# Graph edge convolution with max aggregation, residual and layer normalisation

A Trainium2 kernel in raw Bass, and a series of changes to it. Each change is traced through the code, then its result is given.

The kernel gathers node rows for each edge, runs a two-layer network on every edge, takes the maximum of the messages per destination node, adds the residual and normalises. A flag read from `in_order` chooses between a windowed branch, which handles `2 * GE` edges per step over NI steps, and an `Else` branch that merges edges one at a time. Pool gathers rows with indirect DMAs into `xs` before it reads that flag; in the windowed branch it gathers into `xb`, PE multiplies, ACT evacuates and builds one-hot rows, and DVE scans the running maximum; picked steps get their rows by one-hot matmuls in place of a gather. Each buffer is handed over by a semaphore: `rows_in` and `wide_in` count landed gathers by 16, and `hid_sb`, `run_ready`, `turn_ps` and `rows_sb` count steps between engines. SP streams window keys, resets and tables through NS = 4 slots.

## The inputs

The reference program's inputs, by name, type and shape:

~~~text
x: float32 [6250, 64]
src: int32 [200000]
dst: int32 [200000]
L0_gnn_gamma: float32 [64]
L0_gnn_beta: float32 [64]
L0_gnn_W1: float32 [128, 128]
L0_gnn_b1: float32 [128]
L0_gnn_W2: float32 [128, 64]
L0_gnn_b2: float32 [64]
~~~

## The kernel

This version passes the check below. Parts that the changes do not touch are left out, as marked.

~~~python
import concourse.bass as bass
import concourse.mybir as mybir
import numpy as np
from contextlib import ExitStack
def edge_conv_program(nc, x, src, dst, gamma, beta, W1, b1, W2, b2, out):
    f32, i32, bf16 = mybir.dt.float32, mybir.dt.int32, mybir.dt.bfloat16
    ALU, ACT, AX = mybir.AluOpType, mybir.ActivationFunctionType, mybir.AxisListType
    P = 128
    N, C = x.shape
    E = src.shape[0]
    HID = W1.shape[1]
    C1 = C + 1
    TG = 4
    GE = TG * P
    WI = 2
    WE = WI * GE
    SL = 42
    NPC = 3
    SR = SL * NPC
    WB = 7
    NI = -(-E // (2 * WE)) * WI
    NW = -(-(NI // WI) // WB) * WB
    NI = NW * WI
    S = NW * WE
    BASE = (0, E - S)
    TILES = S // P
    SB = 112
    NB = TILES // SB
    PN, TN = P, -(-N // P)
    LR = N - (PN - 1) * TN
    XG = -(-TN // TG)
    TH = -(-TN // 2)
    AG = -(-TH // TG)
    AU = 2 * AG - (TN % 2 if TH % TG == 1 else 0)
    AS = 4
    NOH = 14
    AHEAD = 5
    PICKED = 28
    REST = 8
    NX = 12
    NXB = 8
    NS = 4
    LB = NW - WB
    GROUPS = [(w, w + WB) for w in range(0, LB, WB)] + [(LB, NW - 2), (NW - 2, NW - 1), (NW - 1, NW)]
    ROWS = 64 + SL
    SCALE = -(2.0 ** 112)
    EPS = 1e-5
    FAR = 1.0e6
    GT = -(-E // P)
    ND = 6
    assert C == 64 and HID == P and S <= E < 2 * S and TILES == NB * SB and 0 < LR < TN and PN * TN <= N + SL and TN == 2 * TH - 1 and NW <= P
    assert E - S >= 1 and 2 * S - E >= GE and SB % TG == 0
    total = PICKED * TN
    picked, fill, tiles = [], [], 0
    for k in range(NI):
        if tiles == (len(picked) + 1) * TN:
            picked.append(k + 1)
        want = total * max(k - 1, 0) // (NI - REST) - tiles
        fill.append(max(0, min(want, 9, (len(picked) + 1) * TN - tiles, total - tiles)))
        tiles += fill[k]
# ... lines 61 to 63 left out
    LAST = NI - 3
    first_step = [0] + [k + 1 for k in picked]
    assert len(picked) == PICKED and tiles == total and picked[-1] < LAST and GROUPS[-3][1] * WI + 2 == NI - 2
    assert all(ahead[k] - NOH <= sum(fill[0:k]) for k in range(NI + 1)) and all(fill[k] == 0 for k in range(2))
    def wide_rows(k):
        return k in gathered and gathered.index(k) >= NX
    def wide_slot(i):
        return (i + NX // 2) % NXB
    taken = [k for k in range(NI) if not wide_rows(k)]
    def sides(k):
        return 1 if k == 0 else 2
    def landed(g):
        return 16 * TG * sides(gathered[g])
    def wide_landed(i):
        return 16 * TG * 2 * (i // NXB + 1)
    keys_dram = nc.dram_tensor("keys_dram", [NW, 2 * WE], bf16, kind="Internal").ap()
    reset_dram = nc.dram_tensor("reset_dram", [NW, 2 * WE], bf16, kind="Internal").ap()
    a_dram = nc.dram_tensor("a_dram", [N + SL, NPC, HID], bf16, kind="Internal").ap()
    b_dram = nc.dram_tensor("b_dram", [P * TN, HID], f32, kind="Internal").ap()
    xp_dram = nc.dram_tensor("xp_dram", [N + SL, C], f32, kind="Internal").ap()
    ctx = ExitStack()
    with ctx:
        def sb(name, shape, dt=f32):
            return ctx.enter_context(nc.sbuf_tensor(name, shape, dt))
        def pb(name, shape, dt=f32):
            return ctx.enter_context(nc.psum_tensor(name, shape, dt))
        def sem(name):
            return ctx.enter_context(nc.semaphore(name))
# ... lines 92 to 144 left out
        bias2 = sb("bias2", [ROWS, WB, C])
        y = sb("y", [ROWS, WB, C])
        norm = sb("norm", [ROWS, 5, WB])
        best = sb("best", [P, 1 + N])
        pair_ix = sb("pair_ix", [P, 2], i32)
        dst_row = sb("dst_row", [1, P], i32)
        col_row = sb("col_row", [1, P], i32)
        msg = sb("msg", [C1, P])
        acc = sb("acc", [P, C1])
        xblk = sb("xblk", [P, C])
        cen_sq = sb("cen_sq", [P, C])
        nrm = sb("nrm", [P, 5])
        yblk = sb("yblk", [P, C])
        src_tv = src_t[:, :].rearrange("p (h b e) -> p h b e", h=2, b=NB)
        src_b = src_t[0:PN, 0:2 * GE]
        xn = late[:, :].rearrange("p (t c) -> p t c", c=C)
        xn_v = late[:, :].rearrange("p (q a) -> p q a", q=TH)
        xf = late[0:C, 0:2 * P]
        node_key = best[0:PN, 0:GE].bitcast(bf16)
        xg = best[:, GE:3 * GE].rearrange("p (u e) -> p u e", u=2)
        onehot = best[0:SR, 3 * GE:5 * GE].bitcast(bf16).rearrange("p (u h e) -> p u h e", u=2, h=2)
        pick = best[:, 5 * GE:5 * GE + 2 * TG * 2 * SL].rearrange("p (u n s) -> p u n s", u=2, s=SL)
        xp = best[:, 7 * GE:9 * GE].rearrange("p (h e) -> p h e", h=2)
# ... lines 168 to 174 left out
            [a_slots[:, g, 0:TG * 2 * HID].rearrange("p (t h c) -> p t h c", t=TG, h=2) for g in (3, 0, 1, 2)] + [xb[:, NX // 2, :, :, :]]
        pair = xs[:, 0, 0, :, :]
        down = best[0:NW, 7 * GE:7 * GE + WE + 1].bitcast(bf16).rearrange("p (h e) -> p h e", h=2)
        a_rows = a_st[:, :, :, :, :, :].rearrange("p s t h w c -> p s (t h) (w c)")
        keys = hid[0:NW, 0, :, :].rearrange("p h e -> p (h e)").bitcast(bf16).rearrange("p (h e) -> p h e", h=2)
        reset = hid[0:NW, 1, :, :].rearrange("p h e -> p (h e)").bitcast(bf16).rearrange("p (h e) -> p h e", h=2)
        step = step_t[0:NW, :, :]
        sums = step_t[:, :, :].rearrange("p h e -> p (h e)")[0:ROWS, 0:WB * C].rearrange("p (w c) -> p w c", c=C)
        res, cen = part[:, :], part_sq[:, :]
        xt = best[:, 0:TH * PN]
        xt_v = xt.rearrange("p (q e) -> p q e", e=PN)
        fold = best[:, TH * PN:TH * PN + P]
        stat = best[:, TH * PN + P:TH * PN + P + 16]
        squares = kb[:, :, :].rearrange("p s e -> p (s e)").bitcast(f32)[:, 0:TH * PN]
        src_f = rb[:, :, :].rearrange("p s e -> p (s e)").bitcast(f32)[0:SB, 0:2 * NB * P]\
            .rearrange("p (h b e) -> p h b e", h=2, b=NB)
        last_r = best[0:NW, 8 * GE:8 * GE + 2 * WE].rearrange("p (h e) -> p h e", h=2)
        ps_x = pb("ps_x", [P, GE])
        ps_h = pb("ps_h", [HID, 2, GE])
# ... lines 194 to 211 left out
        X_PARTS = [(0, 3 * TG), (3 * TG, TH)]
        SRC_GROUPS = [(1, 3), (3, 5), (5, NB)]
        LAST_GROUPS = [(i, h) for i in range(WI) for h in range(2)]
# ... lines 215 to 244 left out
        oh_ready, segment_ps = sem("oh_ready"), sem("segment_ps")
        distance, onehot_ready, pick_ready = sem("distance"), sem("onehot_ready"), sem("pick_ready")
        x_ps, x_sb = sem("x_ps"), sem("x_sb")
        hid_ps, hid_sb = sem("hid_ps"), sem("hid_sb")
        msg_ps, turn_ps, run_ready = sem("msg_ps"), sem("turn_ps"), sem("run_ready")
        rows_sb = sem("rows_sb")
        acc_ps, added = sem("acc_ps"), sem("added")
        end_step, end_sq, end_std, xwin_used = sem("end_step"), sem("end_sq"), sem("end_std"), sem("xwin_used")
        y_ready, y_out, tail_out = sem("y_ready"), sem("y_out"), sem("tail_out")
        g_in, g_pair_in, g_x_ps, g_x_sb = sem("g_in"), sem("g_pair_in"), sem("g_x_ps"), sem("g_x_sb")
        g_hid_ps, g_hid_sb, g_msg_ps, g_msg = sem("g_hid_ps"), sem("g_hid_sb"), sem("g_msg_ps"), sem("g_msg")
        g_col, g_merged, g_block, g_acc_ps, g_acc_sb = sem("g_col"), sem("g_merged"), sem("g_block"), sem("g_acc_ps"), sem("g_acc_sb")
        g_step, g_sq, g_std, g_x_in, g_y, g_out = sem("g_step"), sem("g_sq"), sem("g_std"), sem("g_x_in"), sem("g_y"), sem("g_out")
        block = ctx.enter_context(nc.Block())
        def overlapped(ap, start, rows_, width, stride):
            return bass.AP(tensor=ap.tensor, offset=start, ap=[[stride, rows_], [1, width]])
        def unit_tiles(u):
            return min(TG, (TN + 1 - u % 2) // 2 - u // 2 * TG)
        def node_blocks(eng, body):
            with eng.Fori(0, N // P) as b:
                body(b, b * P)
            if N % P:
                body(N // P, N - P)
        def edge_tiles(eng, body):
            with eng.Fori(0, E // P) as i:
                body(i, i * P)
            if E % P:
                body(E // P, E - P)
        @block.sync
        def _(sp):
# ... lines 275 to 279 left out
            for n, (q0, q1) in enumerate(X_PARTS):
# ... lines 281 to 283 left out
                for p0, p1 in ((0, 112), (112, PN - 1)):
                    sp.dma_start(xn[p0:p1, t0:t1, :], nodes[p0:p1, t0:t1, :]).then_inc(x_in[n], 16)
                sp.dma_start(xn[PN - 1:PN, t0:min(t1, LR), :], rest[:, t0:min(t1, LR), :]).then_inc(x_in[n], 16)
            sp.wait_ge(pads_ready, 2)
# ... lines 288 to 296 left out
            def load_src(m):
                if m > 0:
                    sp.wait_ge(node_key_ready, m)
                for h in range(2):
                    e0 = BASE[h] + picked[m] * GE
                    sp.dma_start(src_b[:, h * GE:(h + 1) * GE],
                                 src[e0:e0 + GE].rearrange("(a e) -> a e", a=1).to_broadcast([PN, GE])).then_inc(src_b_in, 16)
# ... lines 304 to 312 left out
            def load_keys(w):
                s = w % NS
                sp.dma_start(kb[0:SR, s, :], keys_dram[w:w + 1, :].to_broadcast([SR, 2 * WE])).then_inc(key_in[s], 16)
            def load_resets(w):
                s = w % NS
                pair = bass.AP(tensor=reset_dram.tensor, offset=w * 2 * WE, ap=[[WE, 2], [0, C], [1, WE]])
                sp.dma_start(rb[:, s, :], pair).then_inc(rst_in[s], 16)
# ... lines 320 to 342 left out
            def starts(ap, last):
                _, firsts = nc.values_load_multi_w_load_instructions(
                    ap, engines=[mybir.EngineType.SP], min_val=0, max_val=last,
                    skip_runtime_bounds_check_because="in_order is set only where every start lies in 0..last")
                return firsts
            def load_table(w):
                s = w % NS
                firsts = starts(first_a[0:1, :, w], N)
                for h in range(2):
                    sp.dma_start(aw[:, s, h, :], a_dram[bass.ds(firsts[h], SL), :, :].rearrange("n w c -> (n w) c")).then_inc(aw_in[s], 16)
            def load_window(w):
                load_keys(w)
                load_table(w)
                load_resets(w)
            def load_nodes(b):
                if b > 0:
                    sp.wait_ge(xwin_used, b)
                for h in range(2):
                    firsts = starts(first_o[0:1, h, b * WB:(b + 1) * WB], N)
                    for p in range(WB):
                        sp.dma_start(xwin[h * 64:h * 64 + SL, p, :], xp_dram[bass.ds(firsts[p], SL), :]).then_inc(xwin_in, 16)
# ... lines 364 to 371 left out
            with sp.If(windowed == 1):
# ... lines 373 to 397 left out
                sp.wait_ge(y_out, 32 * LB)
                sp.wait_ge(tail_out, 16 * WB)
            with sp.Else():
                sp.wait_ge(xp_out, 16)
# ... lines 402 to 405 left out
                for s in range(AS):
                    sp.wait_ge(a_out[s], 32 * len(range(s, AG, AS)))
                def node_block(b, first):
                    sp.wait_ge(g_step, b * 6 + 2)
                    sp.dma_start(xblk[:, :], x[bass.ds(first, P), :]).then_inc(g_x_in, 16)
                    sp.wait_ge(g_y, b + 1)
                    sp.dma_start(out[bass.ds(first, P), :], yblk[:, :]).then_inc(g_out, 16)
                node_blocks(sp, node_block)
                sp.wait_ge(g_out, 16 + 16 * -(-N // P))
        @block.gpsimd
        def _(pool):
            pool.memset(ident[:, :], 0.0).then_inc(consts_ready, 1)
            pool.wait_ge(consts_ready, 1)
            pool.affine_select(out=ident[:, :], in_=ident[:, :], compare_op=ALU.not_equal, fill=1.0, base=0,
                               pattern=[[-1, P]], channel_multiplier=1).then_inc(consts_ready, 1)
            pool.iota(slot_row[:, :], pattern=[[1, SL]], base=1, channel_multiplier=0,
                      allow_small_or_imprecise_dtypes=True).then_inc(consts_ready, 1)
            pool.iota(slot_rep[:, :], pattern=[[1, SL], [0, NPC]], base=1, channel_multiplier=0,
                      allow_small_or_imprecise_dtypes=True).then_inc(consts_ready, 1)
            pool.iota(part_col[:, :], pattern=[[0, 1]], base=0, channel_multiplier=1,
                      allow_small_or_imprecise_dtypes=True).then_inc(consts_ready, 1)
            def gather(g):
                k = gathered[g]
                b, q = divmod(k * TG, SB)
                for t in range(TG):
                    for h in range(sides(k)):
                        pool.indirect_dma_start(xs[:, g, t, h, :], None, x[:, :],
                                                bass.IndirectOffsetOnAxis(ap=src_ix[:, b, q + t, h:h + 1], axis=0))\
                            .then_inc(rows_in[g], 16)
            def gather_wide(i):
                k = gathered[NX + i]
                u = wide_slot(i)
                if i == 0:
                    pool.wait_ge(b_first, 32)
                    pool.wait_ge(b_out, 32 * (AG - 1))
                if i >= NXB:
                    pool.wait_ge(wide_ps, i - NXB + 1)
                elif i >= NXB - NX // 2:
                    pool.wait_ge(x_ps, 2 * u + 2)
                b, q = divmod(k * TG, SB)
                for t in range(TG):
                    for h in range(2):
                        pool.indirect_dma_start(xb[:, u, t, h, :], None, b_dram[:, :],
                                                bass.IndirectOffsetOnAxis(ap=src_ix[:, b, q + t, h:h + 1], axis=0))\
                            .then_inc(wide_in[u], 16)
            pool.wait_ge(src_ix_ready, 2)
            for g in range(NX):
                gather(g)
            pool.wait_ge(flag_ready, 1)
            windowed = pool.value_load(in_order[0:1, 0:1], min_val=0, max_val=1)
            with pool.If(windowed == 1):
                pool.wait_ge(src_ix_ready, 5)
                for i in range(len(gathered) - NX):
                    gather_wide(i)
                def scatter(p):
                    pool.indirect_dma_start(out[:, :], bass.IndirectOffsetOnAxis(ap=tail_ix[0:ROWS, p:p + 1], axis=0),
                                            y[:, p, :], None, bounds_check=N - 1, oob_is_err=False).then_inc(tail_out, 16)
                pool.wait_ge(tail_ready, 1)
                pool.wait_ge(y_ready, LB // WB + 1)
                pool.wait_ge(y_out, 32 * LB)
                for p in range(WB - 2):
                    scatter(p)
                for p in range(WB - 2, WB):
                    pool.wait_ge(y_ready, len(GROUPS) - WB + p + 1)
                    scatter(p)
            with pool.Else():
                for u in range(NX):
                    pool.wait_ge(rows_in[u], landed(u))
                def edge_tile(i, first):
                    loaded = pool.to_reg(i * 48 + 48)
                    pool.wait_ge(src_ix_ready, 2)
                    pool.wait_ge(g_in, loaded)
                    for side in range(2):
                        pool.indirect_dma_start(pair[:, side, :], None, x[:, :],
                                                bass.IndirectOffsetOnAxis(ap=pair_ix[:, side:side + 1], axis=0)).then_inc(g_pair_in, 16)
                edge_tiles(pool, edge_tile)
        @block.scalar
        def _(act):
# ... lines 484 to 509 left out
            def x_hi_piece(g):
                t0, t1 = g * TG, min(TN, g * TG + TG)
                act.activation(xtab[0:PN, t0:t1, 0, :], xn[0:PN, t0:t1, :], ACT.Copy).then_inc(x_hi, 1)
# ... lines 513 to 517 left out
            def split_hi(u):
                n = unit_tiles(u)
                act.wait_ge(a_ps, u // 2 + 1)
                if u >= 2 * AS and u % 2 == 0:
                    act.wait_ge(a_out[u // 2 % AS], 32 * (u // (2 * AS)))
                act.activation(a_st[0:PN, u // 2 % AS, 0:n, u % 2, 0, :],
                               ps_a[u % 4][0:PN, 0:n * HID].rearrange("p (t c) -> p t c", c=HID), ACT.Copy).then_inc(a_hi, 1)
            def split_mid(u):
                n = unit_tiles(u)
                act.wait_ge(a_rest, u + 1)
                act.activation(a_st[0:PN, u // 2 % AS, 0:n, u % 2, 1, :],
                               ps_a[u % 4][0:PN, 0:n * HID].rearrange("p (t c) -> p t c", c=HID), ACT.Copy).then_inc(a_mid, 1)
# ... lines 530 to 546 left out
            def last_piece(n, i, h):
                act.wait_ge(last_ps, n + 1)
                act.activation(last_v[:, :, :, i, h], last_keys_ps.rearrange("p (t w) -> p t w", w=NW), ACT.Copy).then_inc(last_ready, 1)
            def node_keys(m):
                act.wait_ge(src_b_in, 32 * m + 32)
                if m > 0:
                    act.wait_ge(node_ps, m)
                act.activation(node_key, src_b, ACT.Identity, bias=node0[0:PN, :]).then_inc(node_key_ready, 1)
            def window_onehot(k):
                w, i = divmod(k, WI)
                s = w % NS
                if i == 0:
                    act.wait_ge(key_in[s], 16 * (w // NS + 1))
                act.activation(onehot[:, k % 2, :, :],
                               kb[0:SR, s, :].rearrange("p (h e) -> p h e", h=2)[:, :, i * GE:(i + 1) * GE],
                               ACT.Abs, bias=minus_key[0:SR, :]).then_inc(distance, 1)
                act.wait_ge(distance, k + 1)
                act.activation(onehot[:, k % 2, :, :], onehot[:, k % 2, :, :], ACT.Relu, bias=ones[0:SR, 0:1],
                               scale=-1.0).then_inc(onehot_ready, 1)
# ... lines 566 to 572 left out
            act.wait_ge(weights_ready, 2)
            act.wait_ge(flag_ready, 1)
            windowed = act.value_load(in_order[0:1, 0:1], min_val=0, max_val=1)
            with act.If(windowed == 1):
                def x_mid_piece(g):
                    t0, t1 = g * TG, min(TN, g * TG + TG)
                    act.wait_ge(x_rest, g + 1)
                    act.activation(xtab[0:PN, t0:t1, 1, :], xn[0:PN, t0:t1, :], ACT.Copy).then_inc(x_mid, 1)
                def norm_square(n, c0, c1):
                    act.wait_ge(end_step, n * ND + 4)
                    if n > 0:
                        act.wait_ge(y_out, 32 * WB * min(n, LB // WB))
                    act.activation(y[:, c0:c1, :], bias2[:, c0:c1, :], ACT.Square).then_inc(end_sq, 1)
                def norm_std(n, c0, c1):
                    act.wait_ge(end_step, n * ND + 5)
                    act.activation(norm[:, 3, c0:c1], norm[:, 2, c0:c1], ACT.Sqrt, bias=eps_col[0:ROWS, :], scale=1.0 / C).then_inc(end_std, 1)
                def take_x(k):
                    act.wait_ge(x_ps, gathered.index(k) + 1)
                    act.activation(xg[:, k % 2, :], ps_x[:, :], ACT.Copy).then_inc(x_sb, 1)
                def take_picked(k):
                    act.wait_ge(segment_ps, picked.index(k) + 1)
                    act.activation(xp, ps_g[:, :, :], ACT.Copy).then_inc(x_sb, 1)
                def take_rows(j):
                    act.wait_ge(turn_ps, j + 1)
                    act.activation(rows[:, j % 2, :, 0:C], ps_mr[:, :].rearrange("p (t c) -> p t c", c=C),
                                   ACT.Copy).then_inc(rows_sb, 1)
                def hidden(k):
                    act.wait_ge(hid_ps, k + 1)
                    act.activation(hid[:, k % 2, :, :], ps_h[:, :, :], ACT.Relu, bias=bias1[:, :]).then_inc(hid_sb, 1)
                take_x(0)
                segment = 1
                for k in range(NI - 1):
                    if k + 1 in picked:
                        take_picked(k + 1)
                    if 1 <= k <= 2:
                        last_piece(2 * k - 1, *LAST_GROUPS[2 * k - 1])
                    if k >= 2:
                        take_rows(k - 2)
                    if k + 1 in gathered and not wide_rows(k + 1):
                        take_x(k + 1)
                    hidden(k)
                    if k <= 1:
                        last_piece(2 * k, *LAST_GROUPS[2 * k])
                    if k == 0:
                        window_onehot(1)
                    if k + 2 < NI:
                        window_onehot(k + 2)
                    for g in range(2 * k, min(2 * k + 2, XG)):
                        x_mid_piece(g)
                    if segment < PICKED and k == first_step[segment - 1] + 1:
                        node_keys(segment)
                        segment += 1
                    if k in ends:
                        norm_square(*ends[k])
                        if k == NI - 2:
                            norm_std(*ends[k])
                    if k - 1 in ends:
                        norm_std(*ends[k - 1])
                take_rows(NI - 3)
                take_rows(NI - 2)
                hidden(NI - 1)
                norm_square(*ends[NI])
                norm_std(*ends[NI])
                take_rows(NI - 1)
                norm_square(*ends[NI + 2])
                norm_std(*ends[NI + 2])
            with act.Else():
                def edge_tile(i, first):
                    act.wait_ge(g_merged, i * P + 1)
                    act.dma_start(pair_ix[:, 0:1], src[bass.ds(first, P)].rearrange("(p a) -> p a", a=1)).then_inc(g_in, 16)
# ... lines 643 to 649 left out
                def node_block(b, first):
                    act.wait_ge(g_acc_ps, b + 1)
                    act.wait_ge(g_step, b * 6 + 1)
                    act.activation(acc[:, :], ps_acc[:, 0:C1], ACT.Copy).then_inc(g_acc_sb, 1)
                    act.wait_ge(g_step, b * 6 + 11)
                    act.activation(cen_sq[:, :], cen[:, :], ACT.Square, accum_out=nrm[:, 2:3]).then_inc(g_sq, 1)
                    act.wait_ge(g_sq, b + 1)
                    act.activation(nrm[:, 3:4], nrm[:, 2:3], ACT.Sqrt, bias=eps_col[:, :], scale=1.0 / C).then_inc(g_std, 1)
                node_blocks(act, node_block)
        @block.vector
        def _(dve):
            done = [0]
            def chain(ins):
                done[0] += 1
                ins.then_inc(dve_step, 1)
                dve.wait_ge(dve_step, done[0])
# ... lines 666 to 723 left out
            def split_rest(u):
                n = unit_tiles(u)
                bank = ps_a[u % 4][0:PN, 0:n * HID].rearrange("p (t c) -> p t c", c=HID)
                dve.wait_ge(a_hi, u + 1)
                dve.tensor_tensor(bank, bank, a_st[0:PN, u // 2 % AS, 0:n, u % 2, 0, :], ALU.subtract).then_inc(a_rest, 1)
            def split_lo(u):
                n = unit_tiles(u)
                bank = ps_a[u % 4][0:PN, 0:n * HID].rearrange("p (t c) -> p t c", c=HID)
                dve.wait_ge(a_mid, u + 1)
                dve.tensor_tensor(a_st[0:PN, u // 2 % AS, 0:n, u % 2, 2, :], bank, a_st[0:PN, u // 2 % AS, 0:n, u % 2, 1, :],
                                  ALU.subtract).then_inc(a_lo, 1)
            def take_src(n):
                b0, b1 = SRC_GROUPS[n]
                dve.wait_ge(src_ps, n + 2)
                dve.tensor_copy(src_ix[:, b0:b1, :, :],
                                ps_src[(n + 1) % 2][:, 0:(b1 - b0) * 2 * SB].rearrange("p (b h q) -> p b q h", h=2, q=SB))\
                    .then_inc(src_ix_ready, 1)
# ... lines 741 to 795 left out
            with dve.If(windowed == 1):
                def take_nodes(m):
                    dve.wait_ge(node_key_ready, m + 1)
                    if m > 0:
                        dve.wait_ge(oh_ready, m * TN)
                    dve.tensor_copy(ps_k[0:PN, :], node_key.bitcast(f32)).then_inc(node_ps, 1)
                    dve.wait_ge(node_ps, m + 1)
                def x_rest_piece(g):
                    t0, t1 = g * TG, min(TN, g * TG + TG)
                    dve.wait_ge(x_hi, g + 1)
                    dve.tensor_tensor(xn[0:PN, t0:t1, :], xn[0:PN, t0:t1, :], xtab[0:PN, t0:t1, 0, :], ALU.subtract).then_inc(x_rest, 1)
                def x_lo_piece(g):
                    t0, t1 = g * TG, min(TN, g * TG + TG)
                    dve.wait_ge(x_mid, g + 1)
                    dve.tensor_tensor(xtab[0:PN, t0:t1, 2, :], xn[0:PN, t0:t1, :], xtab[0:PN, t0:t1, 1, :], ALU.subtract).then_inc(x_lo, 1)
                def node_onehot(n):
                    if n % TN == 0:
                        take_nodes(n // TN)
                    dve.tensor_scalar(oh[0:PN, n % NOH, :], node_keys_ps, n % TN + 0.5, None, ALU.is_equal).then_inc(oh_ready, 1)
                def add_bias(n, c0, c1):
                    wn = c1 - c0
                    dve.tensor_tensor(bias2[:, c0:c1, :], acc_v[:, c0:c1, C:C1].to_broadcast([ROWS, wn, C]),
                                      b2b[0:ROWS, :].rearrange("p (a c) -> p a c", a=1).to_broadcast([ROWS, wn, C]),
                                      ALU.mult).then_inc(added, 1)
                    dve.wait_ge(added, n * 2 + 1)
                    dve.tensor_tensor(sums[:, c0:c1, :], acc_v[:, c0:c1, 0:C], bias2[:, c0:c1, :], ALU.add).then_inc(added, 1)
                def norm_sum(n, c0, c1):
# ... lines 823 to 830 left out
                    dve.wait_ge(end_step, n * ND + 2)
                    dve.tensor_scalar(norm[:, 1, c0:c1], norm[:, 0, c0:c1], 1.0 / C, None, ALU.mult).then_inc(end_step, 1)
                    dve.wait_ge(end_step, n * ND + 3)
                    dve.tensor_tensor(bias2[:, c0:c1, :], sums[:, c0:c1, :],
                                      norm[:, 1, c0:c1].rearrange("p (w a) -> p w a", a=1).to_broadcast([ROWS, wn, C]),
                                      ALU.subtract).then_inc(end_step, 1)
                def norm_var(n, c0, c1):
                    dve.wait_ge(end_sq, n + 1)
                    dve.tensor_reduce(norm[:, 2, c0:c1], y[:, c0:c1, :], AX.X, ALU.add).then_inc(end_step, 1)
                def norm_scale(n, c0, c1):
                    wn = c1 - c0
                    dve.wait_ge(end_std, n + 1)
                    dve.reciprocal(norm[:, 4, c0:c1], norm[:, 3, c0:c1]).then_inc(end_step, 1)
                    dve.wait_ge(end_step, n * ND + 6)
                    dve.tensor_tensor(y[:, c0:c1, :], bias2[:, c0:c1, :],
                                      norm[:, 4, c0:c1].rearrange("p (w a) -> p w a", a=1).to_broadcast([ROWS, wn, C]),
                                      ALU.mult).then_inc(y_ready, 1)
                n = 0
                for k in range(NI + 3):
                    upto = ahead[min(k, NI)]
                    early = max(n, upto - 4)
                    if k == NI + 2:
                        dve.wait_ge(acc_ps, 1)
                    elif k >= 2:
                        dve.wait_ge(turn_ps, k - 1)
                    if k in ends:
                        add_bias(*ends[k])
                    if 2 <= k <= NI + 1:
                        if k == 2:
                            dve.wait_ge(last_ready, len(LAST_GROUPS))
                            chain(dve.memset(rows[:, :, :, C:C1], 1.0))
                        dve.tensor_tensor(pick[:, k % 2, :, :], slots_v,
# ... lines 863 to 876 left out
                    if 1 <= k <= NI:
# ... lines 878 to 882 left out
                        dve.tensor_tensor_scan(runmax[:, (k - 1) % 2, :], rb[:, s, i * GE:(i + 1) * GE], ps_mr[:, :],
                                               runmax[:, k % 2, GE - 1:GE], ALU.add, ALU.max).then_inc(run_ready, 1)
                    for g in range(2 * k, min(2 * k + 2, XG)):
                        x_rest_piece(g)
                    for g in range(max(0, 2 * k - 2), min(2 * k, XG)):
                        x_lo_piece(g)
                    if k in ends and k != NI:
                        norm_sum(*ends[k])
                    for n in range(n, upto):
                        node_onehot(n)
                    n = upto
                    if k == NI - 2 or k == NI:
                        norm_var(*ends[k])
                        norm_scale(*ends[k])
                norm_var(*ends[NI + 2])
                norm_scale(*ends[NI + 2])
            with dve.Else():
                dve.wait_ge(node_key_ready, 1)
                dve.wait_ge(last_r_ready, 2)
                dve.memset(best[0:C, :], SCALE).then_inc(g_msg, 1)
                dve.memset(best[C:C1, :], 0.0).then_inc(g_msg, 1)
                dve.memset(msg[C:C1, :], 1.0).then_inc(g_msg, 1)
                def edge_tile(i, first):
                    dve.wait_ge(g_in, i * 48 + 48)
                    dve.tensor_scalar(col_row[:, :], dst_row[:, :], 1.0, None, ALU.add).then_inc(g_col, 1)
                    dve.wait_ge(g_msg_ps, i + 1)
                    dve.wait_ge(g_col, i + 1)
                    dve.tensor_copy(msg[0:C, :], ps_mr[0:C, 0:P]).then_inc(g_msg, 1)
                    with dve.Fori(0, P) as e:
# ... lines 912 to 914 left out
                        dve.tensor_tensor(best[0:C1, bass.ds(node, 1)], best[0:C1, bass.ds(node, 1)], msg[:, bass.ds(e, 1)],
                                          ALU.max).then_inc(g_merged, 1)
                edge_tiles(dve, edge_tile)
                def node_block(b, first):
# ... lines 919 to 924 left out
                    dve.wait_ge(g_step, n0 + 1)
                    dve.scalar_tensor_tensor(res[:, :], res[:, :], 0.0, xblk[:, :], ALU.max, ALU.add).then_inc(g_step, 1)
                    dve.wait_ge(g_step, n0 + 2)
                    dve.tensor_reduce(nrm[:, 0:1], res[:, :], AX.X, ALU.add).then_inc(g_step, 1)
                    dve.wait_ge(g_step, n0 + 3)
                    dve.tensor_scalar(nrm[:, 1:2], nrm[:, 0:1], 1.0 / C, None, ALU.mult).then_inc(g_step, 1)
                    dve.wait_ge(g_step, n0 + 4)
                    dve.tensor_scalar(cen[:, :], res[:, :], nrm[:, 1:2], None, ALU.subtract).then_inc(g_step, 1)
# ... lines 933 to 939 left out
        def _(pe):
# ... lines 941 to 962 left out
            def transpose_src(n):
                b0, b1 = SRC_GROUPS[n]
                for b in range(b0, b1):
                    for h in range(2):
                        c0 = ((b - b0) * 2 + h) * SB
                        last = pe.transpose(ps_src[(n + 1) % 2][:, c0:c0 + SB], src_f[:, h, b, :], ident[0:SB, 0:SB])
                last.then_inc(src_ps, 1)
# ... lines 970 to 995 left out
            for g in range(AG):
                q0, q1 = g * TG, min(TH, g * TG + TG)
                if g == 0:
                    pe.wait_ge(weights_ready, 1)
                if g < 2:
                    pe.wait_ge(a_lo, min(2 * (AG + g - 1), AU))
                else:
                    pe.wait_ge(b_even, g - 1)
                    pe.wait_ge(b_odd, g - 1)
                for q in range(q0, q1):
                    for h in range(min(2, TN - 2 * q)):
# ... lines 1007 to 1012 left out
            pe.wait_ge(b_even, AG)
            pe.wait_ge(b_odd, AU - AG)
            pe.matmul(ps_tail[0:64, :], ones[0:1, 0:64], first_f[:, 0, LB:NW + 1], start=True, stop=True)
            pe.matmul(ps_tail[64:ROWS, :], ones[0:1, 0:SL], first_f[:, 1, LB:NW + 1], start=True, stop=True).then_inc(tail_ps, 1)
            pe.wait_ge(weights_ready, 2)
            pe.wait_ge(tail_ready, 1)
            pe.wait_ge(ones_ready, 3)
            pe.wait_ge(flag_ready, 1)
            windowed = pe.value_load(in_order[0:1, 0:1], min_val=0, max_val=1)
            with pe.If(windowed == 1):
                def wide(n):
                    t = n % TN
                    for h in range(2):
                        last = pe.matmul(ps_g[:, h, :], xtab[0:PN, t, 0:2, :].rearrange("p w c -> p (w c)"),
                                         oh[0:PN, n % NOH, h * GE:(h + 1) * GE], start=t == 0, stop=t == TN - 1)
                    if t == TN - 1:
                        last.then_inc(segment_ps, 1)
                def narrow(n):
                    for h in range(2):
                        pe.matmul(ps_g[h * C:(h + 1) * C, h, :], xtab[0:PN, n % TN, 2, :],
                                  oh[0:PN, n % NOH, h * GE:(h + 1) * GE], start=False, stop=False)
                def select(n, upto):
                    if n < upto and n % TN == 0:
                        parts = (wide, narrow)
                    else:
                        parts = (narrow, wide)
                    for m in range(n, upto):
                        if m < TN and (m % TG == 0 or m == n):
                            pe.wait_ge(x_lo, m // TG + 1)
                        pe.wait_ge(oh_ready, m + 1)
                        parts[0](m)
                    for m in range(n, upto):
                        parts[1](m)
                def last_piece(m, i, h):
                    pe.wait_ge(last_r_ready, h + 1)
                    if m >= 1:
                        pe.wait_ge(last_ready, m)
                    for t in range(TG):
                        e0 = (i * TG + t) * P
                        last = pe.transpose(last_keys_ps[:, t * NW:(t + 1) * NW], last_r[:, h, e0:e0 + P], ident[0:NW, 0:NW])
                    last.then_inc(last_ps, 1)
                def rows_across(k):
                    g = gathered.index(k)
                    pe.wait_ge(rows_in[g], landed(g))
                    for t in range(TG):
                        last = pe.transpose(ps_x[:, t * P:(t + 1) * P], xs[:, g, t, :, :].rearrange("p h c -> p (h c)"), ident[:, :])
                    last.then_inc(x_ps, 1)
                pe.wait_ge(zeros_ready, 4)
                rows_across(0)
                def messages(j):
                    for h in range(2):
                        last = pe.matmul(ps_mr[h * C:(h + 1) * C, :], w2[:, :], hid[:, j % 2, h, :], start=True, stop=True)
                    last.then_inc(msg_ps, 1)
                def turn(j):
                    pe.wait_ge(run_ready, j + 1)
                    for t in range(TG):
                        last = pe.transpose(ps_mr[:, t * P:(t + 1) * P], runmax[:, j % 2, t * P:(t + 1) * P], ident[:, :])
                    last.then_inc(turn_ps, 1)
                def rows_wide(k):
                    i = gathered.index(k) - NX
                    u = wide_slot(i)
                    pe.wait_ge(wide_in[u], wide_landed(i))
                    for h in range(2):
                        for t in range(TG):
# ... lines 1077 to 1096 left out
                def sums_of(j):
                    w, i = divmod(j, WI)
                    p = w % WB
                    pe.wait_ge(pick_ready, j + 1)
                    for t in range(TG):
                        for h in range(2):
                            last = pe.matmul(ps_acc[h * 64:h * 64 + SL, p * C1:(p + 1) * C1], pick[:, j % 2, t * 2 + h, :],
                                             rows[:, j % 2, t * 2 + h, :], start=(i == 0 and t == 0),
                                             stop=(i == WI - 1 and t == TG - 1))
                    if j == NI - 1:
                        last.then_inc(acc_ps, 1)
                def hidden_layer(k):
                    if wide_rows(k):
                        rows_wide(k)
                        hidden_dst(k)
                    else:
                        hidden_dst(k)
                        hidden_src(k)
                def older(k):
                    if k >= 2:
                        pe.wait_ge(rows_sb, k - 1)
                    messages(k - 1)
                    if k >= 2:
                        sums_of(k - 2)
                n = 0
                for k in range(NI - 1):
# ... lines 1123 to 1129 left out
                    else:
                        pe.wait_ge(hid_sb, k)
                    if k + 1 in gathered and not wide_rows(k + 1):
                        rows_across(k + 1)
                    if k == 1:
                        pe.wait_ge(onehot_ready, 2)
                    if k >= LAST:
                        older(k)
                    hidden_layer(k)
                    if k <= 1:
                        last_piece(2 * k, *LAST_GROUPS[2 * k])
                    if 1 <= k < LAST:
                        older(k)
                    if k + 1 in picked:
                        pe.wait_ge(x_sb, taken.index(k + 1) + 1)
                    select(n, n + fill[k])
                    n += fill[k]
                turn(NI - 3)
                pe.wait_ge(hid_sb, NI - 1)
                pe.wait_ge(rows_sb, NI - 2)
                messages(NI - 2)
                sums_of(NI - 3)
                turn(NI - 2)
                pe.wait_ge(rows_sb, NI - 1)
                sums_of(NI - 2)
                hidden_layer(NI - 1)
                pe.wait_ge(hid_sb, NI)
                messages(NI - 1)
                turn(NI - 1)
                pe.wait_ge(rows_sb, NI)
                sums_of(NI - 1)
            with pe.Else():
                def edge_tile(i, first):
                    gathered = pe.to_reg(i * 32 + 32)
                    pe.wait_ge(consts_ready, 4)
                    pe.wait_ge(g_pair_in, gathered)
                    for side in range(2):
                        last = pe.transpose(ps_x[0:C, side * P:(side + 1) * P], pair[:, side, :], ident[:, :])
                    last.then_inc(g_x_ps, 1)
                    pe.wait_ge(g_x_sb, i + 1)
                    pe.matmul(ps_h[:, 0, 0:P], w_xs[0:C, :], xf[:, 0:P], start=True, stop=False)
                    pe.matmul(ps_h[:, 0, 0:P], w_ab[0:C, :], xf[:, P:2 * P], start=False, stop=True).then_inc(g_hid_ps, 1)
                    pe.wait_ge(g_hid_sb, i + 1)
                    pe.matmul(ps_mr[0:C, 0:P], w2[:, :], hid[:, 0, 0, 0:P], start=True, stop=True).then_inc(g_msg_ps, 1)
                edge_tiles(pe, edge_tile)
                def node_block(b, first):
                    pe.wait_ge(g_acc_sb, b + 1)
                    pe.wait_ge(g_block, b + 1)
                    pe.transpose(ps_acc[:, 0:C1], msg[:, :], ident[0:C1, 0:C1]).then_inc(g_acc_ps, 1)
                node_blocks(pe, node_block)
_INS = ["x", "src", "dst", "L0_gnn_gamma", "L0_gnn_beta", "L0_gnn_W1", "L0_gnn_b1", "L0_gnn_W2", "L0_gnn_b2"]
def kernel(**inputs):
# ... lines 1182 to 1185 left out
    for name in _INS:
        a = np.ascontiguousarray(inputs[name])
        arrays[f"in_{name}"] = a
        args.append(nc.dram_tensor(f"in_{name}", a.shape, mybir.dt.from_np(a.dtype), kind="ExternalInput").ap())
    out = nc.dram_tensor("out_0", inputs["x"].shape, mybir.dt.float32, kind="ExternalOutput").ap()
# ... lines 1191 to 1194 left out
~~~

## The check

Each version is built for the chip and then run in the instruction-level simulator with its race detector on. The run must end, and the outputs must be finite and agree with the reference within bounds. A version can fail by a data race (a PSUM bank conflict among them), a semaphore race, a deadlock, NaN or inf, wrong values, a read of memory that it has not written, or a refusal by the build. The simulator fills memory that was never written with NaN and refuses most reads of bytes that still belong to an earlier tile.

## Change 1, to the kernel above

This one passes the check and is taken as given; a later change starts from it.

~~~diff
--- before.py
+++ after.py
@@ -151,10 +151,8 @@
         col_row = sb("col_row", [1, P], i32)
         msg = sb("msg", [C1, P])
         acc = sb("acc", [P, C1])
-        xblk = sb("xblk", [P, C])
-        cen_sq = sb("cen_sq", [P, C])
+        spacer = sb("spacer", [P, 3 * C])
         nrm = sb("nrm", [P, 5])
-        yblk = sb("yblk", [P, C])
         src_tv = src_t[:, :].rearrange("p (h b e) -> p h b e", h=2, b=NB)
         src_b = src_t[0:PN, 0:2 * GE]
         xn = late[:, :].rearrange("p (t c) -> p t c", c=C)
@@ -181,6 +179,7 @@
         step = step_t[0:NW, :, :]
         sums = step_t[:, :, :].rearrange("p h e -> p (h e)")[0:ROWS, 0:WB * C].rearrange("p (w c) -> p w c", c=C)
         res, cen = part[:, :], part_sq[:, :]
+        xblk, cen_sq, yblk = spacer[:, 0:C], spacer[:, C:2 * C], spacer[:, 2 * C:3 * C]
         xt = best[:, 0:TH * PN]
         xt_v = xt.rearrange("p (q e) -> p q e", e=PN)
         fold = best[:, TH * PN:TH * PN + P]
~~~

## Change 2, to the kernel above

~~~diff
--- before.py
+++ after.py
@@ -429,6 +429,11 @@
                 b, q = divmod(k * TG, SB)
                 for t in range(TG):
                     for h in range(sides(k)):
+                        n = t * sides(k) + h
+                        if n >= 2:
+                            pool.wait_ge(rows_in[g], 16 * (n - 1))
+                        elif g > 0:
+                            pool.wait_ge(rows_in[g - 1], landed(g - 1) - 16 * (1 - n))
                         pool.indirect_dma_start(xs[:, g, t, h, :], None, x[:, :],
                                                 bass.IndirectOffsetOnAxis(ap=src_ix[:, b, q + t, h:h + 1], axis=0))\
                             .then_inc(rows_in[g], 16)
@@ -445,6 +450,11 @@
                 b, q = divmod(k * TG, SB)
                 for t in range(TG):
                     for h in range(2):
+                        n = t * 2 + h
+                        if n >= 2:
+                            pool.wait_ge(wide_in[u], wide_landed(i) - landed(1) + 16 * (n - 1))
+                        elif i > 0:
+                            pool.wait_ge(wide_in[wide_slot(i - 1)], wide_landed(i - 1) - 16 * (1 - n))
                         pool.indirect_dma_start(xb[:, u, t, h, :], None, b_dram[:, :],
                                                 bass.IndirectOffsetOnAxis(ap=src_ix[:, b, q + t, h:h + 1], axis=0))\
                             .then_inc(wide_in[u], 16)
~~~

The change makes Pool wait, before each indirect DMA in gather and gather_wide, until a count says the DMA two places earlier has landed. Two things are to be checked: whether each partial count on rows_in[g] or wide_in[u] identifies landed DMAs while another DMA on that semaphore is in flight, and whether every count is reachable from DMAs already issued, including across groups and reused slots.

In `gather`, `n` numbers the DMAs of one group, and all of them add 16 to the same `rows_in[g]`. For g = 0 the DMAs n = 0 and n = 1 get no wait. Before n = 2 Pool executes `pool.wait_ge(rows_in[g], 16 * (n - 1))`, a wait for 16, with both earlier DMAs issued and 32 on the way. The Trainium skill's page "DMA: Bandwidth & Descriptors" says that a Pool DMA's 16 increments come one from each engine, and that two DMAs in flight on one semaphore can fill a count between them. The value 16 may be nine engines of the first DMA and seven of the second, so it names neither. That is a semaphore race on `rows_in[0]`.

Every count is reachable: 16 * (n - 1) is below the 16 * n issued, and in `gather_wide` the base is 128 * (i // NXB), what a slot's earlier uses added. The partial counts there are a second fault of the same kind, but `gather` runs first. A chip would only start a DMA sooner, since `rows_across` waits for the full `landed(g)`.

Verdict: it fails with a semaphore race.

Result: the version failed with a semaphore race.

~~~text
SemaphoreRace: Pool (I-4938) waits for semaphore $166 rows_in0 >= 16, which can be met by Pool (I-4932) (incremented it to 16) and also by Pool (I-4935) (incremented it to 32): on hardware the wait may pass after either.
~~~

## Change 3, to the kernel above

~~~diff
--- before.py
+++ after.py
@@ -155,6 +155,7 @@
         cen_sq = sb("cen_sq", [P, C])
         nrm = sb("nrm", [P, 5])
         yblk = sb("yblk", [P, C])
+        spacer = sb("spacer", [P, 1])
         src_tv = src_t[:, :].rearrange("p (h b e) -> p h b e", h=2, b=NB)
         src_b = src_t[0:PN, 0:2 * GE]
         xn = late[:, :].rearrange("p (t c) -> p t c", c=C)
@@ -251,6 +252,7 @@
         acc_ps, added = sem("acc_ps"), sem("added")
         end_step, end_sq, end_std, xwin_used = sem("end_step"), sem("end_sq"), sem("end_std"), sem("xwin_used")
         y_ready, y_out, tail_out = sem("y_ready"), sem("y_out"), sem("tail_out")
+        spaced = sem("spaced")
         g_in, g_pair_in, g_x_ps, g_x_sb = sem("g_in"), sem("g_pair_in"), sem("g_x_ps"), sem("g_x_sb")
         g_hid_ps, g_hid_sb, g_msg_ps, g_msg = sem("g_hid_ps"), sem("g_hid_sb"), sem("g_msg_ps"), sem("g_msg")
         g_col, g_merged, g_block, g_acc_ps, g_acc_sb = sem("g_col"), sem("g_merged"), sem("g_block"), sem("g_acc_ps"), sem("g_acc_sb")
@@ -424,6 +426,11 @@
                       allow_small_or_imprecise_dtypes=True).then_inc(consts_ready, 1)
             pool.iota(part_col[:, :], pattern=[[0, 1]], base=0, channel_multiplier=1,
                       allow_small_or_imprecise_dtypes=True).then_inc(consts_ready, 1)
+            handshakes = [0]
+            def space():
+                pool.memset(spacer[:, :], 0.0).then_inc(spaced, 1)
+                handshakes[0] += 1
+                pool.wait_ge(spaced, handshakes[0])
             def gather(g):
                 k = gathered[g]
                 b, q = divmod(k * TG, SB)
@@ -432,6 +439,7 @@
                         pool.indirect_dma_start(xs[:, g, t, h, :], None, x[:, :],
                                                 bass.IndirectOffsetOnAxis(ap=src_ix[:, b, q + t, h:h + 1], axis=0))\
                             .then_inc(rows_in[g], 16)
+                        space()
             def gather_wide(i):
                 k = gathered[NX + i]
                 u = wide_slot(i)
@@ -448,6 +456,7 @@
                         pool.indirect_dma_start(xb[:, u, t, h, :], None, b_dram[:, :],
                                                 bass.IndirectOffsetOnAxis(ap=src_ix[:, b, q + t, h:h + 1], axis=0))\
                             .then_inc(wide_in[u], 16)
+                        pool.memset(spacer[:, :], 0.0)
             pool.wait_ge(src_ix_ready, 2)
             for g in range(NX):
                 gather(g)
~~~

The change adds a one-column tensor spacer that Pool clears after each indirect DMA, through the waiting helper space() in gather and through a bare memset in gather_wide. Two things are to be checked: whether successive memsets of spacer in gather_wide are ordered without a semaphore between them, and whether each wait on spaced matches the increments that space() has issued.

In `gather_wide` the loop body is an indirect DMA followed by `pool.memset(spacer[:, :], 0.0)`, which carries no increment. For i = 0 and t = 0, the passes h = 0 and h = 1 therefore issue memset, DMA, memset, all on Pool, and no wait stands between the two memsets. Both write all 128 partitions of `spacer`. The Trainium skill's page "GPSIMD Engine Reference" says that completion gates only what waits on the instruction's semaphore and does not hold back the next Pool instruction. The second write is unordered after the first, which is a data race on `spacer`.

`space()` gives its memset `.then_inc(spaced, 1)`, raises `handshakes[0]` by one and waits for that number. The j-th call waits for j with j memsets issued, so every wait is exact, and the last one also orders the first bare memset. The pair of bare memsets after it is uncovered.

A chip would not be harmed: each Q7 core keeps its own 16 partitions in order, and both memsets store zeros.

Verdict: it fails with a data race.

Result: the version failed with a data race.

~~~text
RaceCondition: Single-core race (core 0)
WRITE(spacer) without proper synchronization with prior op WRITE(spacer) which is Pool instruction #196, but this WRITE is only synchronized with Pool instructions through #194.
Prior Instruction I-5408 :  PL Memset out=[dt.float32@spacer_set:[[1, 128], [1, 1]]] mode=Const constant=0 
Current Instruction I-5412 :  PL Memset out=[dt.float32@spacer_set:[[1, 128], [1, 1]]] mode=Const constant=0 
~~~

## Change 4, to the kernel above

This one passes the check and is taken as given; a later change starts from it.

~~~diff
--- before.py
+++ after.py
@@ -424,6 +424,9 @@
                       allow_small_or_imprecise_dtypes=True).then_inc(consts_ready, 1)
             pool.iota(part_col[:, :], pattern=[[0, 1]], base=0, channel_multiplier=1,
                       allow_small_or_imprecise_dtypes=True).then_inc(consts_ready, 1)
+            tables_at = {(3, 2): (weights_ready, 1), (4, 0): (a_lo, 1), (4, 2): (a_lo, 4), (5, 0): (a_lo, 6), (5, 2): (a_lo, 8),
+                         (6, 0): (a_lo, 10), (6, 2): (a_lo, AU), (7, 0): (b_odd, 2), (7, 2): (b_odd, AU - AG),
+                         (8, 0): (flag_ready, 1), (8, 2): (last_r_ready, 1), (9, 0): (last_r_ready, 2)}
             def gather(g):
                 k = gathered[g]
                 b, q = divmod(k * TG, SB)
~~~

## Change 5, on top of change 4

This one passes the check and is taken as given; a later change starts from it.

~~~diff
--- before.py
+++ after.py
@@ -39,6 +39,7 @@
     REST = 8
     NX = 12
     NXB = 8
+    LEAD = (10.5, 5.0)
     NS = 4
     LB = NW - WB
     GROUPS = [(w, w + WB) for w in range(0, LB, WB)] + [(LB, NW - 2), (NW - 2, NW - 1), (NW - 1, NW)]
@@ -70,6 +71,10 @@
     def wide_slot(i):
         return (i + NX // 2) % NXB
     taken = [k for k in range(NI) if not wide_rows(k)]
+    def progress(m):
+        last = 8 * (len(gathered) - NX)
+        step = gathered[NX] + (NI - gathered[NX]) * m / last
+        return divmod(int(4 * (step - LEAD[0] + (LEAD[0] - LEAD[1]) * m / last)), 4)
     def sides(k):
         return 1 if k == 0 else 2
     def landed(g):
~~~

## Change 6, on top of change 5

~~~diff
--- before.py
+++ after.py
@@ -436,6 +436,8 @@
                 k = gathered[g]
                 b, q = divmod(k * TG, SB)
                 for t in range(TG):
+                    if (g, t) in tables_at:
+                        pool.wait_ge(*tables_at[g, t])
                     for h in range(sides(k)):
                         pool.indirect_dma_start(xs[:, g, t, h, :], None, x[:, :],
                                                 bass.IndirectOffsetOnAxis(ap=src_ix[:, b, q + t, h:h + 1], axis=0))\
@@ -453,6 +455,15 @@
                 b, q = divmod(k * TG, SB)
                 for t in range(TG):
                     for h in range(2):
+                        step, quarter = progress(8 * i + 2 * t + h)
+                        if step >= 2 and quarter == 0:
+                            pool.wait_ge(rows_sb, step - 1)
+                        if step >= 2 and quarter == 1:
+                            pool.wait_ge(hid_sb, step + 1)
+                        if step >= 2 and quarter == 2:
+                            pool.wait_ge(run_ready, step)
+                        if step >= 2 and quarter == 3:
+                            pool.wait_ge(oh_ready, ahead[step])
                         pool.indirect_dma_start(xb[:, u, t, h, :], None, b_dram[:, :],
                                                 bass.IndirectOffsetOnAxis(ap=src_ix[:, b, q + t, h:h + 1], axis=0))\
                             .then_inc(wide_in[u], 16)
@@ -623,22 +634,22 @@
                         last_piece(2 * k, *LAST_GROUPS[2 * k])
                     if k == 0:
                         window_onehot(1)
-                    if k + 2 < NI:
+                    if k + 2 <= LAST:
                         window_onehot(k + 2)
                     for g in range(2 * k, min(2 * k + 2, XG)):
                         x_mid_piece(g)
                     if segment < PICKED and k == first_step[segment - 1] + 1:
                         node_keys(segment)
                         segment += 1
-                    if k in ends:
+                    if k in ends and k < NI - 2:
                         norm_square(*ends[k])
-                        if k == NI - 2:
-                            norm_std(*ends[k])
                     if k - 1 in ends:
                         norm_std(*ends[k - 1])
                 take_rows(NI - 3)
+                norm_square(*ends[NI - 2])
+                norm_std(*ends[NI - 2])
+                hidden(NI - 1)
                 take_rows(NI - 2)
-                hidden(NI - 1)
                 norm_square(*ends[NI])
                 norm_std(*ends[NI])
                 take_rows(NI - 1)
@@ -856,7 +867,7 @@
                 n = 0
                 for k in range(NI + 3):
                     upto = ahead[min(k, NI)]
-                    early = max(n, upto - 4)
+                    early = total if upto == total else max(n, upto - 4)
                     if k == NI + 2:
                         dve.wait_ge(acc_ps, 1)
                     elif k >= 2:
@@ -899,7 +910,10 @@
                     for n in range(n, upto):
                         node_onehot(n)
                     n = upto
-                    if k == NI - 2 or k == NI:
+                    if k == NI - 1:
+                        norm_var(*ends[k - 1])
+                        norm_scale(*ends[k - 1])
+                    if k == NI:
                         norm_var(*ends[k])
                         norm_scale(*ends[k])
                 norm_var(*ends[NI + 2])
@@ -1039,18 +1053,18 @@
                     for h in range(2):
                         pe.matmul(ps_g[h * C:(h + 1) * C, h, :], xtab[0:PN, n % TN, 2, :],
                                   oh[0:PN, n % NOH, h * GE:(h + 1) * GE], start=False, stop=False)
-                def select(n, upto):
-                    if n < upto and n % TN == 0:
-                        parts = (wide, narrow)
-                    else:
-                        parts = (narrow, wide)
+                def select(n, upto, between):
                     for m in range(n, upto):
                         if m < TN and (m % TG == 0 or m == n):
                             pe.wait_ge(x_lo, m // TG + 1)
                         pe.wait_ge(oh_ready, m + 1)
-                        parts[0](m)
+                        if m % TN < TN - 1:
+                            wide(m)
+                    between()
                     for m in range(n, upto):
-                        parts[1](m)
+                        narrow(m)
+                    if n < upto and upto % TN == 0:
+                        wide(upto - 1)
                 def last_piece(m, i, h):
                     pe.wait_ge(last_r_ready, h + 1)
                     if m >= 1:
@@ -1146,21 +1160,23 @@
                     hidden_layer(k)
                     if k <= 1:
                         last_piece(2 * k, *LAST_GROUPS[2 * k])
-                    if 1 <= k < LAST:
+                    if 1 <= k < LAST and k + 1 in picked:
                         older(k)
-                    if k + 1 in picked:
                         pe.wait_ge(x_sb, taken.index(k + 1) + 1)
-                    select(n, n + fill[k])
+                    def older_between():
+                        if 1 <= k < LAST and k + 1 not in picked:
+                            older(k)
+                    select(n, n + fill[k], older_between)
                     n += fill[k]
                 turn(NI - 3)
                 pe.wait_ge(hid_sb, NI - 1)
                 pe.wait_ge(rows_sb, NI - 2)
                 messages(NI - 2)
                 sums_of(NI - 3)
+                hidden_layer(NI - 1)
                 turn(NI - 2)
                 pe.wait_ge(rows_sb, NI - 1)
                 sums_of(NI - 2)
-                hidden_layer(NI - 1)
                 pe.wait_ge(hid_sb, NI)
                 messages(NI - 1)
                 turn(NI - 1)
~~~

The change paces Pool's gathers with waits, runs older between the wide and narrow matmuls of select, and reorders the last steps on ACT, DVE and PE. Two things are to be checked: whether onehot and onehot_ready still serve steps NI - 2 and NI - 1 under the new window_onehot bound, and whether oh_ready reaches the count select awaits before older issues messages(k - 1).

The ACT loop is `for k in range(NI - 1)`. Under `if k + 2 <= LAST`, with `LAST = NI - 3`, its highest call is `window_onehot(NI - 3)`; the calls for NI - 2 and NI - 1 are gone. NI is `NW * WI` with WI = 2, so `divmod(NI - 2, WI)` is (NW - 1, 0), and the lost call held `act.wait_ge(key_in[s], 16 * (w // NS + 1))` for the last window. `load_keys` still adds 16 for that window, while ACT's last wait on the slot, for window NW - 5, is 16 lower. SP closes on `y_out` and `tail_out`. The program ends with that increment unawaited, a semaphore race on `key_in`.

A second fault is in the values: `onehot` slots 0 and 1 keep steps NI - 4 and NI - 3. Outputs are compared only after the program's end, so the semaphore is met first.

`select` waits for `oh_ready` at m + 1, raised by DVE's `node_onehot`, and then calls `between()`. From k = LAST on, `older(k)` runs ahead of `hidden_layer(k)` and `older_between` issues nothing. This place holds no wait on `key_in`, so it cannot replace the lost one.

Verdict: it fails with a semaphore race.

Result: the version failed with a semaphore race.

~~~text
SemaphoreRace: The program ends on core 0 but no engine of the core is ordered after these semaphore increments. Wait for each on core 0 before the program ends (a plain Pool drain also waits for Pool's own DMAs):
  semaphore $188 key_in1: SP (I-4744) (incremented it to 400)
~~~

## Change 7, to the kernel above

~~~diff
--- before.py
+++ after.py
@@ -48,6 +48,7 @@
     FAR = 1.0e6
     GT = -(-E // P)
     ND = 6
+    SPACE = 384
     assert C == 64 and HID == P and S <= E < 2 * S and TILES == NB * SB and 0 < LR < TN and PN * TN <= N + SL and TN == 2 * TH - 1 and NW <= P
     assert E - S >= 1 and 2 * S - E >= GE and SB % TG == 0
     total = PICKED * TN
@@ -155,6 +156,7 @@
         cen_sq = sb("cen_sq", [P, C])
         nrm = sb("nrm", [P, 5])
         yblk = sb("yblk", [P, C])
+        spacer = sb("spacer", [P, SPACE])
         src_tv = src_t[:, :].rearrange("p (h b e) -> p h b e", h=2, b=NB)
         src_b = src_t[0:PN, 0:2 * GE]
         xn = late[:, :].rearrange("p (t c) -> p t c", c=C)
@@ -432,6 +434,7 @@
                         pool.indirect_dma_start(xs[:, g, t, h, :], None, x[:, :],
                                                 bass.IndirectOffsetOnAxis(ap=src_ix[:, b, q + t, h:h + 1], axis=0))\
                             .then_inc(rows_in[g], 16)
+                        pool.memset(spacer[:, :], 0.0)
             def gather_wide(i):
                 k = gathered[NX + i]
                 u = wide_slot(i)
@@ -448,6 +451,7 @@
                         pool.indirect_dma_start(xb[:, u, t, h, :], None, b_dram[:, :],
                                                 bass.IndirectOffsetOnAxis(ap=src_ix[:, b, q + t, h:h + 1], axis=0))\
                             .then_inc(wide_in[u], 16)
+                        pool.memset(spacer[:, :], 0.0)
             pool.wait_ge(src_ix_ready, 2)
             for g in range(NX):
                 gather(g)
~~~

The change adds a tensor spacer of 384 float32 columns and a Pool memset of it after every indirect DMA in gather and gather_wide. Two things are to be checked: whether SBUF has room for SPACE more columns on top of the existing tensors, and whether successive memsets of spacer are ordered with no semaphore or wait between them.

SPACE is 384, so `spacer` takes 384 * 4 = 1,536 bytes of each partition, beside tensors in an SBUF of 224 KiB active per partition. Room is a matter for the build alone. The width changes how long a memset runs and gives it no increment and no wait, so it does not bear on the order of the writes.

`gather` issues, per DMA, the indirect copy and then `pool.memset(spacer[:, :], 0.0)`. In the first group, g = 0, the sequence on Pool is DMA, memset, DMA, memset. The DMA's `.then_inc(rows_in[g], 16)` tells of the DMA, and Pool does not wait on it here; the memsets raise nothing. Both memsets write the same 384 columns of all 128 partitions, and issue on the Pool queue is not completion: the next Pool instruction may start before the last has finished on every core. The second write of `spacer` is unordered after the first, a data race at the first pair. The pairs in `gather_wide` repeat it later.

Only the simulator's rule is broken: each Q7 core serves its own 16 partitions in order, and every memset stores zeros.

Verdict: it fails with a data race.

Result: the version failed with a data race.

~~~text
RaceCondition: Single-core race (core 0)
WRITE(spacer) without proper synchronization with prior op WRITE(spacer) which is Pool instruction #12, but this WRITE is only synchronized with Pool instructions through #7.
Prior Instruction I-4933 :  PL Memset out=[dt.float32@spacer_set:[[384, 128], [1, 384]]] mode=Const constant=0 
Current Instruction I-4937 :  PL Memset out=[dt.float32@spacer_set:[[384, 128], [1, 384]]] mode=Const constant=0 
~~~

## Change 8, on top of change 1

~~~diff
--- before.py
+++ after.py
@@ -250,6 +250,7 @@
         acc_ps, added = sem("acc_ps"), sem("added")
         end_step, end_sq, end_std, xwin_used = sem("end_step"), sem("end_sq"), sem("end_std"), sem("xwin_used")
         y_ready, y_out, tail_out = sem("y_ready"), sem("y_out"), sem("tail_out")
+        spaced = sem("spaced")
         g_in, g_pair_in, g_x_ps, g_x_sb = sem("g_in"), sem("g_pair_in"), sem("g_x_ps"), sem("g_x_sb")
         g_hid_ps, g_hid_sb, g_msg_ps, g_msg = sem("g_hid_ps"), sem("g_hid_sb"), sem("g_msg_ps"), sem("g_msg")
         g_col, g_merged, g_block, g_acc_ps, g_acc_sb = sem("g_col"), sem("g_merged"), sem("g_block"), sem("g_acc_ps"), sem("g_acc_sb")
@@ -423,6 +424,11 @@
                       allow_small_or_imprecise_dtypes=True).then_inc(consts_ready, 1)
             pool.iota(part_col[:, :], pattern=[[0, 1]], base=0, channel_multiplier=1,
                       allow_small_or_imprecise_dtypes=True).then_inc(consts_ready, 1)
+            handshakes = [0]
+            def space():
+                pool.memset(spacer[:, :], 0.0).then_inc(spaced, 1)
+                handshakes[0] += 1
+                pool.wait_ge(spaced, handshakes[0])
             def gather(g):
                 k = gathered[g]
                 b, q = divmod(k * TG, SB)
@@ -447,6 +453,7 @@
                         pool.indirect_dma_start(xb[:, u, t, h, :], None, b_dram[:, :],
                                                 bass.IndirectOffsetOnAxis(ap=src_ix[:, b, q + t, h:h + 1], axis=0))\
                             .then_inc(wide_in[u], 16)
+                        space()
             pool.wait_ge(src_ix_ready, 2)
             for g in range(NX):
                 gather(g)
~~~

The change adds a helper space() that clears spacer on Pool and waits for that memset through spaced, and calls it after every indirect DMA in gather_wide. Two things are to be checked: whether no live data of xblk, cen_sq or yblk is in spacer whenever space() runs, and whether each wait on spaced equals the number of memsets issued by then.

`spacer` holds `xblk`, `cen_sq` and `yblk` in its 192 columns. SP's and DVE's uses of `xblk`, SP's store from `yblk` and ACT's Square into `cen_sq` stand in `node_block`, under `Else`. `space()` is called from `gather_wide` alone, which Pool runs under `with pool.If(windowed == 1)`. Pool and ACT load `windowed` from the same `in_order[0:1, 0:1]`, and SP and DVE branch on `windowed == 1` as well. One run takes one side: when the memsets run, the slices carry no data, and when the slices carry data, no memset runs.

Each call issues one memset with `.then_inc(spaced, 1)`, adds one to `handshakes[0]` and waits for that value. `gather_wide` is unrolled in Python with 4 * 2 = 8 calls per group, so after group i the count is 8 * (i + 1) in the build and on `spaced` alike. The j-th wait needs j increments, of which j - 1 were already awaited, so only the memset just issued can meet it. That memset depends on no other engine, so the wait ends, and it orders each write of `spacer` behind the one before. The last increment is awaited too.

Verdict: it passes the check.

Result: the version passed the check.

## Change 9, on top of change 8

~~~diff
--- before.py
+++ after.py
@@ -151,8 +151,11 @@
         col_row = sb("col_row", [1, P], i32)
         msg = sb("msg", [C1, P])
         acc = sb("acc", [P, C1])
-        spacer = sb("spacer", [P, 3 * C])
+        xblk = sb("xblk", [P, C])
+        cen_sq = sb("cen_sq", [P, C])
         nrm = sb("nrm", [P, 5])
+        yblk = sb("yblk", [P, C])
+        spacer = sb("spacer", [P, 1])
         src_tv = src_t[:, :].rearrange("p (h b e) -> p h b e", h=2, b=NB)
         src_b = src_t[0:PN, 0:2 * GE]
         xn = late[:, :].rearrange("p (t c) -> p t c", c=C)
@@ -179,7 +182,6 @@
         step = step_t[0:NW, :, :]
         sums = step_t[:, :, :].rearrange("p h e -> p (h e)")[0:ROWS, 0:WB * C].rearrange("p (w c) -> p w c", c=C)
         res, cen = part[:, :], part_sq[:, :]
-        xblk, cen_sq, yblk = spacer[:, 0:C], spacer[:, C:2 * C], spacer[:, 2 * C:3 * C]
         xt = best[:, 0:TH * PN]
         xt_v = xt.rearrange("p (q e) -> p q e", e=PN)
         fold = best[:, TH * PN:TH * PN + P]
@@ -434,9 +436,15 @@
                 b, q = divmod(k * TG, SB)
                 for t in range(TG):
                     for h in range(sides(k)):
+                        n = t * sides(k) + h
+                        if n >= 2:
+                            pool.wait_ge(rows_in[g], 16 * (n - 1))
+                        elif g > 0:
+                            pool.wait_ge(rows_in[g - 1], landed(g - 1) - 16 * (1 - n))
                         pool.indirect_dma_start(xs[:, g, t, h, :], None, x[:, :],
                                                 bass.IndirectOffsetOnAxis(ap=src_ix[:, b, q + t, h:h + 1], axis=0))\
                             .then_inc(rows_in[g], 16)
+                        space()
             def gather_wide(i):
                 k = gathered[NX + i]
                 u = wide_slot(i)
~~~

The change makes spacer a one-column tensor apart from xblk, cen_sq and yblk, and adds rows_in waits and a space() call around each indirect DMA in gather. Two things are to be checked: whether each partial count on rows_in identifies landed DMAs while another on that semaphore is in flight, and whether handshakes matches spaced across gather and gather_wide.

In group g = 0, DMAs n = 0 and n = 1 are issued without a wait on `rows_in`, each adding 16 to `rows_in[0]`. Between them `space()` waits on `spaced`, which counts memsets and says nothing of a DMA's landing. Before n = 2, `pool.wait_ge(rows_in[g], 16 * (n - 1))` asks for 16 of the 32 on the way. Each DMA's 16 is made of single increments from 16 engines that finish independently, so 16 can be reached with neither DMA complete. The count identifies no DMA: a semaphore race on `rows_in[0]`. For g > 0, n = 0 waits for `landed(g - 1) - 16`, which is partial in the same way and comes later.

`handshakes` is one list for both helpers. Each `space()` issues one memset, adds one and waits for that number; `gather` runs for all NX groups before `gather_wide` continues the same count. The j-th wait meets j memsets, and successive writes of `spacer` are ordered. This place holds.

On a chip the early pass would only start a gather sooner, since `rows_across` waits for the full `landed(g)`.

Verdict: it fails with a semaphore race.

Result: the version failed with a semaphore race.

~~~text
SemaphoreRace: Pool (I-4942) waits for semaphore $166 rows_in0 >= 16, which can be met by Pool (I-4932) (incremented it to 16) and also by Pool (I-4937) (incremented it to 32): on hardware the wait may pass after either.
~~~
